# A change to a kernel

A Trainium2 kernel in Tile. Each change is traced through the code before it is run; then its result is given, and at the end why.

## The kernel

This version passes the check below. Parts that the changes do not touch are left out, as marked.

~~~python
import math
from contextlib import ExitStack
import numpy as np
import concourse.bass as bass
import concourse.tile as tile
from concourse import mybir
from concourse.masks import make_identity
from concourse._compat import with_exitstack
F32 = mybir.dt.float32
BF16 = mybir.dt.bfloat16
I32 = mybir.dt.int32
F32R = mybir.dt.float32r
AF = mybir.ActivationFunctionType
ALU = mybir.AluOpType
AX = mybir.AxisListType
PSUM = bass.MemoryType.PSUM
DRAM = bass.MemoryType.DRAM
P = 128
H, D = 16, 16
NG, HG = 4, 4
E = H * D
NE, TOP_K = 8, 2
# ... lines 23 to 36 stand in the diff
FAR_AWAY = 1 << 20
FULL, GRAN = 3, 256
def bucket_of(rel):
    rel = np.asarray(rel, np.int32)
    nb = NBUCKET // 2
    exact = nb // 2
    dist = np.abs(rel)
    large = np.log(np.maximum(dist, 1).astype(np.float32) / np.float32(exact))
    large = large / np.float32(math.log(MAX_DIST / exact)) * np.float32(nb - exact)
    large = np.minimum((np.float32(exact) + large).astype(np.int32), nb - 1)
    return (rel > 0) * nb + np.where(dist < exact, dist, large)
# ... lines 48 to 52 left out
def tile_attention_moe(
    ctx: ExitStack,
    tc: tile.TileContext,
    x: bass.AP,
    wq: bass.AP,
    wk: bass.AP,
    wv: bass.AP,
    wo: bass.AP,
    bq: bass.AP,
    kcl: bass.AP,
    kcr: bass.AP,
    bv: bass.AP,
# ... lines 65 to 77 left out
):
    nc = tc.nc
    B, N, _ = x.shape
    T = B * N
    NI = N // P
    NCH = N // CH
    IPC = CH // P
    NK = E // P
    NF = FF // P
    CAP = capacity(T)
# ... lines 88 to 91 left out
    keep = ctx.enter_context(tc.tile_pool(name="keep", bufs=1))
    dram = ctx.enter_context(tc.tile_pool(name="dram", bufs=1, space=DRAM))
    xd = dram.tile([ROWS, E + META], F32, name="xd")
    yd = dram.tile([FB0 + 1, E], F32, name="yd")
    ident = keep.tile([P, P], F32, name="ident")
    make_identity(nc, ident)
# ... lines 98 to 101 left out
    def layernorm(ypool, ys, outs, tag):
        n = len(ys)
        mv = ypool.tile([P, n, 2], F32, tag=f"mv{tag}", name="mv")
        for t, y in enumerate(ys):
# ... lines 106 to 109 left out
        nc.vector.tensor_scalar(rstd, mv[:, :, 1], EPS, None, ALU.add)
        rs = ypool.tile([P, n], F32, tag=f"rs{tag}", name="rs")
        nc.gpsimd.tensor_tensor(rs, rstd, neghalf[:, :n], ALU.pow)
        for t, (y, o) in enumerate(zip(ys, outs)):
            nc.vector.tensor_scalar(
                o, y, mv[:, t, 0:1], rs[:, t : t + 1], ALU.subtract, ALU.mult
            )
    with ExitStack() as at:
        cst = at.enter_context(tc.tile_pool(name="cst", bufs=1))
        perb = at.enter_context(tc.tile_pool(name="perb", bufs=2))
        once = at.enter_context(tc.tile_pool(name="once", bufs=1))
# ... lines 121 to 127 stand in the diff
        STEPS = NI * NCH
        UNITS = B * UB
# ... lines 130 to 141 stand in the diff
        nc.sync.dma_start(
            out=gb_ld.rearrange("p g o -> p (g o)"), in_=gru_b.to_broadcast([P, 8])
        )
        gw_ld = cst.tile([P, 2, 4], F32, name="gw_ld")
        nc.sync.dma_start(out=gw_ld.rearrange("p g o -> p (g o)"), in_=gru_w)
        gc_sb = cst.tile([P, H], F32, name="gc_sb")
        nc.sync.dma_start(out=gc_sb, in_=gru_c.to_broadcast([P, H]))
        wq_sb = cst.tile([P, NK, E], F32, name="wq_sb")
        wk_sb = cst.tile([P, NK, E], F32, name="wk_sb")
        bq_sb = cst.tile([P, NK], F32, name="bq_sb")
        bk_sb = cst.tile([P, NK], F32, name="bk_sb")
        for sb, src in ((wk_sb, wk), (wq_sb, wq)):
            for k in range(NK):
                nc.scalar.dma_start(
                    out=sb[:, k, :].rearrange("p (h d) -> p h d", d=D),
                    in_=src[k * P : (k + 1) * P, :].rearrange("p (h w) -> p h w", w=32)[
                        :, :, :D
                    ],
                )
        for h in range(H):
            k, r = divmod(h * D, P)
            nc.scalar.dma_start(
                out=bk_sb[r : r + D, k : k + 1],
                in_=kcl[8:9, h * 32 : h * 32 + D].rearrange("o d -> d o"),
            )
            nc.scalar.dma_start(
                out=bq_sb[r : r + D, k : k + 1],
                in_=bq[(h % HG) * 32 : (h % HG) * 32 + D, h // HG : h // HG + 1],
# ... lines 170 to 173 left out
        bo_sb = cst.tile([P, E], F32, name="bo_sb")
# ... lines 175 to 185 left out
        scale = 1.0 / math.sqrt(D)
# ... lines 187 to 190 left out
        gb = cst.tile([P, 2], F32, name="gb")
# ... lines 192 to 202 left out
        anti = cst.tile([P, P], F32, name="anti")
        nc.gpsimd.memset(anti, 0.0)
        nc.gpsimd.affine_select(
            out=anti, in_=anti, compare_op=ALU.not_equal, fill=1.0, base=-(P - 1),
            pattern=[[1, P]], channel_multiplier=1,
        )
        ones = cst.tile([P, P], F32, name="ones")
        nc.gpsimd.memset(ones, 1.0)
        later = cst.tile([P, P], F32, name="later")
        nc.gpsimd.memset(later, -1.0)
        nc.gpsimd.affine_select(
            out=later, in_=later, compare_op=ALU.is_gt, fill=0.0, base=0,
            pattern=[[-1, P]], channel_multiplier=1,
        )
        sel = cst.tile([4, 4, 32], F32, name="sel")
        nc.gpsimd.memset(sel, 0.0)
        nc.gpsimd.affine_select(
            out=sel, in_=sel, compare_op=ALU.not_equal, fill=1.0, base=0,
            pattern=[[-1, 4], [0, 32]], channel_multiplier=1,
        )
        rank = cst.tile([P, NE], F32, name="rank")
        nc.gpsimd.iota(
            rank, pattern=[[-1, NE]], base=NE, channel_multiplier=0,
            allow_small_or_imprecise_dtypes=True,
        )
        number = cst.tile([P, NI], F32, name="number")
        nc.gpsimd.iota(
            number, pattern=[[P, NI]], base=0, channel_multiplier=1,
# ... lines 231 to 237 stand in the diff
        nc.vector.tensor_copy(embT, pe[:H, :NBUCKET])
        strip = work.tile([H, STRIP], F32, tag="bias", name="strip")
        buckets = bucket_of(np.arange(STRIP) - EDGE)
        cuts = [0, *(np.flatnonzero(np.diff(buckets)) + 1), STRIP]
        for lo, hi in zip(cuts[:-1], cuts[1:]):
            bk = int(buckets[lo])
            nc.vector.tensor_copy(
                strip[:, int(lo) : int(hi)],
                embT[:, bk : bk + 1].to_broadcast([H, int(hi - lo)]),
            )
        back = work.tile([H, STRIP], F32, tag="bias", name="back")
        for lo, hi in zip(cuts[:-1], cuts[1:]):
            bk = int(buckets[lo])
            nc.vector.tensor_copy(
                back[:, STRIP - int(hi) : STRIP - int(lo)],
                embT[:, bk : bk + 1].to_broadcast([H, int(hi - lo)]),
            )
        nc.sync.dma_start(out=stripd, in_=back)
        blocks = dram.tile([H, P, WIN], F32, name="blocks")
# ... lines 257 to 276 stand in the diff
                "(p r c) -> p r c", p=P, c=E
            )
            r = flat.shape[1]
# ... lines 280 to 285 stand in the diff
        for t in QS:
            nc.gpsimd.tensor_copy(t[R_FAR:], pattern[R_FAR:R_ALL])
        for h in range(HP):
            for part in range(2):
                r = R_FAR + part * NI
                nc.sync.dma_start(out=pattern[r : r + NI, h, :], in_=kcr[:NI, :])
            nc.sync.dma_start(out=pattern[R_SHIFT:R_ALL, h, :], in_=kcr[8:9, :])
        for t in KS:
            nc.gpsimd.tensor_copy(t[R_FAR:], pattern[R_FAR:R_ALL])
        incl = [cst.tile([P, NE + 1, NI], F32, name=f"incl{i}") for i in range(2)]
# ... lines 296 to 298 left out
        at.enter_context(tc.manual_schedule())
        def clearing():
            for rows in (xd[:, :], yd[1:, :]):
                per, width = rows.shape[0] // P, rows.shape[1]
                spread = rows.rearrange("(p n) e -> p n e", p=P)
                for lo in range(0, per, 4):
                    n = min(4, per - lo)
                    nc.sync.dma_start(
                        out=spread[:, lo : lo + n, :],
                        in_=zero[:, :, :width].to_broadcast([P, n, width]),
                    )
                    yield
# ... lines 311 to 330 stand in the diff
                for tt in range(2):
                    for k in range(NK):
                        nc.tensor.matmul(
                            pg[:, tt, :],
                            xT[:, k, (t + tt) * P : (t + tt + 1) * P],
                            wg[:, k].rearrange("p h g -> p (h g)"),
                            start=(k == 0),
                            stop=(k == NK - 1),
                        )
                nc.vector.tensor_tensor(
                    z[:, t : t + 2].rearrange("p t h g -> p (t h) g"),
                    pg.rearrange("p t (h g) -> p (t h) g", g=2),
                    gb.unsqueeze(1).to_broadcast([P, 2 * H, 2]),
                    ALU.add,
# ... lines 345 to 443 stand in the diff
            for j in range(0, NI, 2):
                pv = bank("pv")
                pvv = pv.rearrange("p (j e) -> p j e", j=2)
                for jj in range(2):
                    for k in range(NK):
                        nc.tensor.matmul(
                            pvv[:, jj, :],
                            xT[:, k, (j + jj) * P : (j + jj + 1) * P],
                            wv_sb[:, k, :],
                            start=(k == 0),
                            stop=(k == NK - 1),
                        )
                for jj in range(2):
                    nc.vector.tensor_tensor(
                        v[:, j + jj, :, 0:D],
                        pvv[:, jj, :].rearrange("p (h d) -> p h d", h=H),
                        bv_sb.rearrange("p (h d) -> p h d", h=H),
# ... lines 461 to 466 stand in the diff
                po = bank("po")
                pov = po.rearrange("p (t e) -> p t e", t=2)
                for tt in range(2):
                    for k in range(NK):
                        nc.tensor.matmul(
                            pov[:, tt, :],
                            oD[:, k, (t + tt) * P : (t + tt + 1) * P],
                            wo_sb[:, k, :],
                            start=(k == 0),
                            stop=(k == NK - 1),
                        )
                nc.vector.tensor_tensor(
                    xt[:, t : t + 2, :E], xt[:, t : t + 2, :E], pov, ALU.add
                )
                yield
            mv = rt.tile([P, NI, 2], F32, tag="mva", name="mva")
            for t in range(NI):
                st = rt.tile([P, 6], F32, tag="sta", name="sta")
                nc.vector.bn_stats(st, xt[:, t, :E])
                nc.vector.bn_aggr(mv[:, t, :], st)
                if t % 2:
                    yield
            rstd = rt.tile([P, NI], F32, tag="rstda", name="rstda")
            nc.vector.tensor_scalar(rstd, mv[:, :, 1], EPS, None, ALU.add)
            rs = rt.tile([P, NI], F32, tag="rsa", name="rsa")
            nc.gpsimd.tensor_tensor(rs, rstd, neghalf, ALU.pow)
            yield
            yield
# ... lines 495 to 502 left out
            for t in range(0, NI, 2):
# ... lines 504 to 510 left out
                x1T = rt.tile([P, 2, NK, P], F32, tag="x1T", name="x1T")
# ... lines 512 to 522 left out
            def small(tag, *shape):
                return rt.tile([P, *shape], F32, tag=tag, name=f"{tag}{b}")
# ... lines 525 to 539 left out
            for k in range(TOP_K):
# ... lines 541 to 545 left out
                first = small(f"first{k}", NI)
# ... lines 547 to 604 left out
            ts = slice(b * NI, (b + 1) * NI)
            for k in range(TOP_K):
                nc.vector.tensor_tensor(oh[k], oh[k], place, ALU.mult)
                s = small(f"s{k}", NI)
                nc.vector.tensor_reduce(s, oh[k], AX.X, ALU.add)
                diff = small(f"diff{k}", NI)
                nc.vector.tensor_tensor(diff, fbrow, s, ALU.subtract)
                nc.vector.tensor_tensor(diff, diff, fell, ALU.mult)
                nc.vector.tensor_tensor(s, s, diff, ALU.add)
                nc.vector.tensor_copy(slot_i[k][:, ts], s)
                nc.vector.tensor_scalar(xt[:, :, M_PL + k], s, 1.0, None, ALU.add)
                nc.vector.tensor_tensor(top[k], top[k], both, ALU.mult)
                nc.vector.tensor_tensor(xt[:, :, M_W + k], top[k], stay, ALU.mult)
                yield
            nc.vector.tensor_tensor(xt[:, :, M_W], xt[:, :, M_W], fell, ALU.add)
            nc.vector.tensor_scalar(
                xt[:, :, M_TOK], number, float(b * N), None, ALU.add
            )
            yield
            for t in range(NI):
                col = b * NI + t
                for k in range(TOP_K):
                    nc.gpsimd.indirect_dma_start(
                        out=xd[:, :],
                        out_offset=bass.IndirectOffsetOnAxis(
                            ap=slot_i[k][:, col : col + 1], axis=0
                        ),
# ... lines 632 to 642 stand in the diff
                nc.sync.dma_start(
# ... lines 644 to 649 stand in the diff
                    in_=fd[b % 2][:, :, hp * HP : (hp + 1) * HP, :].rearrange(
# ... lines 651 to 713 stand in the diff
                for a in range(0, 6, 2):
                    dgb[a] = diagonal(0, a // 2)
# ... lines 716 to 755 stand in the diff
            )
        def stack_shift(u):
            nc.scalar.copy(QS[u % 3][R_SHIFT:R_ALL], STG[R_SHIFT:R_ALL])
# ... lines 759 to 777 stand in the diff
                    me.gb[j][:, :, off : off + hi - lo],
                    ALU.add,
                )
            pr = work.tile([P, HP, CH], F32, tag="pr", name=f"pr{u}_{j}", bufs=3)
            nc.scalar.activation(pr, sc, AF.Exp)
            me.pr = (me.pr if c else []) + [pr]
        def products(u, j, prs):
            b, hp = divmod(u, UB)
            for c in range(NCH):
                for h in range(HP):
                    r = (c * HP + h) * 32
                    nc.tensor.matmul(
                        o_acc[r : r + D + 1, :],
                        batches[b].v[:, j, hp * HP + h, :],
# ... lines 792 to 795 left out
        def finish(u, stage):
            b, hp = divmod(u, UB)
            me = units[u]
            if stage == 0:
                me.osb = work.tile([P, CH], F32, tag="osb", name=f"osb{u}", bufs=1)
                nc.scalar.copy(me.osb, o_acc)
                me.sums = rt.tile([P, 4 * CH // P], F32, tag="sums", name=f"sums{u}")
                for r in range(4):
                    nc.sync.dma_start(
                        out=me.sums[r * 32 : (r + 1) * 32, :],
# ... lines 806 to 809 left out
            elif stage == 1:
                nc.vector.reciprocal(me.sums, me.sums)
                me.recs = rt.tile([4, CH], F32, tag="recs", name=f"recs{u}")
                for r in range(4):
                    nc.sync.dma_start(
                        out=me.recs[r : r + 1, :].rearrange("o (p n) -> o p n", p=32),
                        in_=me.sums[r * 32 : (r + 1) * 32, :],
                    )
            else:
                pb = bank("pb")
                nc.tensor.matmul(
                    pb, sel.rearrange("p h m -> p (h m)"), me.recs, start=True, stop=True
                )
                nc.vector.tensor_tensor(me.osb, me.osb, pb, ALU.mult)
                if hp == 0:
                    batches[b].oD = once.tile([P, NK, N], F32, tag="oD", name=f"oD{b}")
                oD = batches[b].oD
                k, r0 = divmod(hp * HP * D, P)
                for c in range(NCH):
                    for h in range(HP):
                        r = (c * HP + h) * 32
                        nc.sync.dma_start(
                            out=oD[r0 + h * D : r0 + (h + 1) * D, k, c * CH : (c + 1) * CH],
                            in_=me.osb[r : r + D, :],
                        )
# ... lines 835 to 841 stand in the diff
        clear = clearing()
        for u in range(2):
            for which in range(2):
# ... lines 845 to 852 stand in the diff
                stack_shift(0)
        run_out(first)
# ... lines 855 to 900 stand in the diff
            if u and s == 2:
                finish(u - 1, 1)
# ... lines 903 to 909 stand in the diff
        tok = ex.enter_context(tc.tile_pool(name="tok", bufs=4))
        hid = ex.enter_context(tc.tile_pool(name="hid", bufs=2))
        sm = ex.enter_context(tc.tile_pool(name="sm", bufs=3))
        ps_t = ex.enter_context(tc.tile_pool(name="ps_t", bufs=2, space=PSUM))
        ps_h = ex.enter_context(tc.tile_pool(name="ps_h", bufs=4, space=PSUM))
        ps_y = ex.enter_context(tc.tile_pool(name="ps_y", bufs=2, space=PSUM))
        b1_sb = wpool.tile([P, NE + 1, NF], F32, name="b1_sb", bufs=1)
        nc.sync.dma_start(out=b1_sb, in_=b1)
        place1 = wpool.tile([P, IPC], F32, name="place1", bufs=1)
        nc.gpsimd.iota(
            place1, pattern=[[P, IPC]], base=1, channel_multiplier=1,
# ... lines 921 to 923 left out
        def load_rows(row, size, tag="xs", bufs=3):
            xs = tok.tile(
                [P, size // P, E + META], F32, tag=tag, name=f"xs{row}", bufs=bufs
            )
            nc.sync.dma_start(
                out=xs,
                in_=xd[row : row + size, :].rearrange("(t p) e -> p t e", p=P),
            )
            return xs
        def chunk(e, row, size, xs, w1_sb, w2_sb, b2_sb):
            n = size // P
            xsT = hid.tile([P, NK, CH], F32, tag="xsT", name=f"xsT{row}")
            for k in range(NK):
                pt = ps_t.tile([P, CH], F32, tag="pt", name=f"pt{row}_{k}")
# ... lines 938 to 945 left out
            for k in range(TOP_K):
                end = small(f"end{k}")
# ... lines 948 to 957 left out
            end = ends[0]
            if e < NE:
                end = small("end")
                nc.vector.tensor_tensor(end, ends[0], ends[1], ALU.add)
            dst = small("dst")
# ... lines 963 to 993 left out
            for f in range(NF):
# ... lines 995 to 1003 left out
                nc.scalar.activation(
                    hT[:, f, :size], ph[:, :size], AF.Gelu, bias=b1_sb[:, e, f : f + 1],
                    scale=1.0,
# ... lines 1007 to 1009 left out
                py = ps_y.tile([P, E], F32, tag="py", name=f"py{row}_{t}")
# ... lines 1011 to 1057 left out
        rest = CAP - FULL * CH
        ws = expert_weights(0)
        xs = load_rows(0, CH)
        for e in range(NE):
            count = nc.values_load(counts[0:1, e : e + 1])
            for c in range(FULL):
                if c < FULL - 1:
                    then = load_rows(e * CAP + (c + 1) * CH, CH)
                else:
                    then = load_rows(e * CAP + FULL * CH, rest, "xr", 1)
                    first = load_rows((e + 1) * CAP, CH)
# ... lines 1069 to 1082 left out
def laid_out(inputs):
# ... lines 1084 to 1103 left out
    laid = {
# ... lines 1105 to 1113 left out
        "gru_w": np.tile(i["gru_W"].T, (P // D, 1)),
# ... lines 1115 to 1127 left out
def kernel(**inputs):
# ... lines 1129 to 1133 left out
    args = [
        nc.dram_tensor(name, a.shape, mybir.dt.from_np(a.dtype), kind="ExternalInput").ap()
# ... lines 1136 to 1138 left out
    args.append(nc.dram_tensor("out_0_dram", shape, F32, kind="ExternalOutput").ap())
# ... lines 1140 to 1143 left out
~~~

## The check

Each version is built for the chip and then run in the instruction-level simulator with its race detector on. The run must end, and the outputs must be finite and agree with the reference within bounds. A version can fail by a data race, a semaphore race, a deadlock, NaN or inf, wrong values, a read of memory that it has not written, or a refusal by the build. The simulator fills memory that was never written with NaN and refuses most reads of bytes that still belong to an earlier tile. Tile gives a tile its slot at its first write; tiles of one tag take their slots in the order in which the code first writes them, while other ready work may be reordered; a deadlock over slots is found when the kernel is built.

## Change 1, to the kernel above

~~~diff
--- before.py
+++ after.py
@@ -23,14 +23,18 @@
 FF = 1024
 NBUCKET, MAX_DIST = 80, 200
 CH = 512
+REACH = 192
 NEAR = 2
 EDGE = (NEAR + 1) * P - 1
 STRIP = 2 * EDGE + 2
-WIN = (2 * NEAR + 1) * P
+WIN = P + 2 * REACH
+HALF = P // 2
+MWIN = (2 * NEAR + 1) * P - HALF
 FAR_ROW, SHIFT_ROW = D, D + 8
 R_FAR, R_SHIFT, R_ALL = 4 * D, 96, 97
 HP = 2
-LEAD = 20
+LEAD = 21
+SHIFT_AT = -(LEAD - 1) % 16
 EPS = 1e-5
 META = 5
 M_TOK, M_PL, M_W = E, E + 1, E + 3
@@ -121,7 +125,7 @@
         work = at.enter_context(tc.tile_pool(name="work", bufs=2))
         rt = at.enter_context(tc.tile_pool(name="rt", bufs=1))
         ps_s = at.enter_context(tc.tile_pool(name="ps_s", bufs=2, space=PSUM))
-        ps_m = at.enter_context(tc.tile_pool(name="ps_m", bufs=2, space=PSUM))
+        ps_m = at.enter_context(tc.tile_pool(name="ps_m", bufs=1, space=PSUM))
         ps_x = at.enter_context(tc.tile_pool(name="ps_x", bufs=1, space=PSUM))
         ps_o = at.enter_context(tc.tile_pool(name="ps_o", bufs=1, space=PSUM))
         UB = H // HP
@@ -130,12 +134,21 @@
         def bank(name):
             return ps_x.tile([P, CH], F32, tag="bank", name=name)
         def load_x(b):
-            xt = perb.tile([P, NI, E + META], F32, tag="xt", name=f"xt{b}")
+            xt = once.tile([P, NI, E + META], F32, tag="xt", name=f"xt{b}")
             nc.sync.dma_start(
                 out=xt[:, :, :E], in_=x[b].rearrange("(t p) e -> p t e", p=P)
             )
-            return xt
-        xt_first = load_x(0)
+            batches[b].xt = xt
+        def load_piece(b, n):
+            xp = work.tile([P, 2, E], F32, tag="xp", name=f"xp{b}_{n}")
+            nc.sync.dma_start(
+                out=xp,
+                in_=x[b, n * 2 * P : (n + 1) * 2 * P, :].rearrange(
+                    "(t p) e -> p t e", p=P
+                ),
+            )
+            return xp
+        first_pieces = [load_piece(0, n) for n in range(2)]
         emb = work.tile([NBUCKET, H], F32, tag="osb", name="emb", bufs=1)
         nc.sync.dma_start(out=emb, in_=rel)
         gb_ld = cst.tile([P, 2, 4], F32, name="gb_ld")
@@ -231,7 +244,7 @@
             allow_small_or_imprecise_dtypes=True,
         )
         stripd = dram.tile([H, STRIP], F32, name="stripd")
-        stripb = dram.tile([H, STRIP], BF16, name="stripb")
+        stripb = dram.tile([2, H, STRIP], BF16, name="stripb")
         pe = bank("pe")
         nc.tensor.transpose(pe[:H, :NBUCKET], emb, ident[:NBUCKET, :NBUCKET])
         embT = cst.tile([H, NBUCKET], F32, name="embT")
@@ -257,20 +270,32 @@
         sd = stripd[:, :]
         nc.sync.dma_start(
             out=blocks,
-            in_=bass.AP(sd.tensor, sd.offset + P, [[STRIP, H], [-1, P], [1, WIN]]),
+            in_=bass.AP(
+                sd.tensor, sd.offset + EDGE + 1 - REACH, [[STRIP, H], [-1, P], [1, WIN]]
+            ),
         )
-        strip16 = work.tile([H, STRIP], BF16, tag="biasb", name="strip16")
-        nc.vector.tensor_copy(strip16, strip)
-        nc.sync.dma_start(out=stripb, in_=strip16)
-        far = bucket_of(np.arange(NEAR * P + 1, N))
-        farn = bucket_of(-np.arange(NEAR * P + 1, N))
+        strip16 = work.tile([H, 2, STRIP], BF16, tag="biasb", name="strip16")
+        nc.vector.memset(strip16, 0.0)
+        nc.vector.tensor_copy(strip16[:, 0, : STRIP - HALF], strip[:, HALF:])
+        nc.vector.tensor_tensor(
+            strip16[:, 1, : STRIP - HALF], strip[:, : STRIP - HALF], strip[:, HALF:],
+            ALU.subtract,
+        )
+        nc.sync.dma_start(out=stripb.rearrange("a h u -> h a u"), in_=strip16)
+        far = bucket_of(np.arange(REACH + 1, N))
+        farn = bucket_of(-np.arange(REACH + 1, N))
         assert len(set(far)) == 1 and len(set(farn)) == 1
-        far_bk = (int(farn[0]), int(far[0]))
+        farb = cst.tile([P, 2, H], F32, name="farb")
+        for side, bk in enumerate((int(farn[0]), int(far[0]))):
+            nc.sync.dma_start(
+                out=farb[:, side, :], in_=rel[bk : bk + 1, :].to_broadcast([P, H])
+            )
         zero = cst.tile([P, 1, E + META], F32, name="zero")
         nc.gpsimd.memset(zero, 0.0)
         gd = [dram.tile([H, N], F32, name=f"gd{i}") for i in range(2)]
         qd = [dram.tile([2, E, N], F32, name=f"qd{i}") for i in range(2)]
         kd = [dram.tile([2, E, N], F32, name=f"kd{i}") for i in range(2)]
+        dd = [dram.tile([2, E, N // 2], F32, name=f"dd{i}") for i in range(2)]
         fd = [dram.tile([2, NI, H, N], F32, name=f"fd{i}") for i in range(2)]
         for t in fd:
             flat = t.rearrange("a j h n -> (a j h n)").rearrange(
@@ -280,6 +305,7 @@
             nc.sync.dma_start(out=flat, in_=zero[:, :, :E].to_broadcast([P, r, E]))
         QS = [cst.tile([R_ALL, HP, N], F32R, name=f"qs{i}") for i in range(3)]
         KS = [cst.tile([R_ALL, HP, N], F32R, name=f"ks{i}") for i in range(3)]
+        KD = [cst.tile([4 * D, HP, N // 2], F32R, name=f"ks_d{i}") for i in range(2)]
         STG = cst.tile([P, HP, N], F32, name="stage")
         pattern = STG
         nc.gpsimd.memset(pattern[R_FAR:], 0.0)
@@ -311,20 +337,24 @@
             nc.sync.dma_start(out=yd[0:1, :], in_=zero[0:1, 0, :E])
         class Batch:
             pass
-        def prologue(b, xt, me):
-            me.xt = xt
+        def prologue(b, pieces):
+            me = batches[b]
             xT = once.tile([P, NK, N], F32, tag="xT", name=f"xT{b}")
-            for k in range(NK):
-                for c in range(NCH):
-                    pt = bank("pt")
-                    for i in range(IPC):
+            for n in range(NI // 2):
+                pt = bank("pt")
+                ptv = pt.rearrange("p (k t n) -> p k t n", k=NK, t=2)
+                for k in range(NK):
+                    for t in range(2):
                         nc.tensor.transpose(
-                            pt[:, i * P : (i + 1) * P],
-                            xt[:, c * IPC + i, k * P : (k + 1) * P],
-                            ident,
+                            ptv[:, k, t, :], pieces[n][:, t, k * P : (k + 1) * P], ident
                         )
-                    nc.scalar.copy(xT[:, k, c * CH : (c + 1) * CH], pt)
-                    yield
+                nc.scalar.copy(
+                    xT[:, :, n * 2 * P : (n + 1) * 2 * P],
+                    pt.rearrange("p (k n) -> p k n", k=NK),
+                )
+                if n + 2 < NI // 2:
+                    pieces.append(load_piece(b, n + 2))
+                yield
             z = work.tile([P, NI, H, 2], F32, tag="z", name="z", bufs=1)
             for t in range(0, NI, 2):
                 pg = bank("pg")[:, : 4 * H].rearrange("p (t m) -> p t m", t=2)
@@ -345,99 +375,105 @@
                 )
                 yield
             z = z.rearrange("p t h g -> p (t h) g")
-            nc.gpsimd.tensor_tensor(
-                xt[:, :, :E], xt[:, :, :E], bo_sb.unsqueeze(1).to_broadcast([P, NI, E]),
-                ALU.add,
-            )
-            yield
             nc.scalar.activation(z, z, AF.Tanh, scale=0.5)
             yield
             nc.vector.tensor_scalar(z, z, 0.5, 0.5, ALU.mult, ALU.add)
-            g = rt.tile([P, NI, H], F32, tag="g", name="g")
+            g3 = rt.tile([P, NI, 3, H], F32, tag="g", name="g")
+            g = g3[:, :, 0, :]
+            za, zb = (z[:, :, i].rearrange("p (t h) -> p t h", t=NI) for i in range(2))
             nc.vector.tensor_tensor(
-                g,
-                z[:, :, 1].rearrange("p (t h) -> p t h", t=NI),
-                gc_sb.unsqueeze(1).to_broadcast([P, NI, H]),
-                ALU.mult,
-            )
-            gf = g.rearrange("p t h -> p (t h)")
-            nc.vector.scalar_tensor_tensor(gf, gf, 1.0, z[:, :, 0], ALU.subtract, ALU.mult)
-            nc.vector.tensor_scalar(gf, gf, 2.0, None, ALU.add)
+                g, zb, gc_sb.unsqueeze(1).to_broadcast([P, NI, H]), ALU.mult
+            )
+            nc.vector.scalar_tensor_tensor(g, g, 1.0, za, ALU.subtract, ALU.mult)
+            nc.vector.tensor_scalar(g, g, 2.0, None, ALU.add)
+            for side in range(2):
+                nc.vector.tensor_tensor(
+                    g3[:, :, 1 + side, :], g,
+                    farb[:, side, :].unsqueeze(1).to_broadcast([P, NI, H]), ALU.mult,
+                )
             yield
             pr = bank("pr")
-            nc.tensor.matmul(pr[:, : NI * H], anti, gf, start=True, stop=True)
+            nc.tensor.matmul(
+                pr[:, : NI * H].rearrange("p (t h) -> p t h", t=NI), anti, g,
+                start=True, stop=True,
+            )
             me.grev = rt.tile([P, NI, H], F32, tag="grev", name="grev", bufs=2)
             nc.vector.tensor_copy(me.grev.rearrange("p t h -> p (t h)"), pr[:, : NI * H])
             yield
             for c in range(NCH):
-                pt = bank("pgt")
+                pt = bank("pgt")[: 3 * H, :]
                 for i in range(IPC):
                     nc.tensor.transpose(
-                        pt[:H, i * P : (i + 1) * P], g[:, c * IPC + i, :], ident
-                    )
-                gT = work.tile([H, CH], F32, tag="qk", name="gT")
-                nc.scalar.copy(gT, pt[:H, :])
-                nc.sync.dma_start(out=gd[b % 2][:, c * CH : (c + 1) * CH], in_=gT)
-                fs = []
-                for side, bk in enumerate(far_bk):
-                    f = rt.tile([H, CH], F32, tag=("far", "x1T")[side], name="far")
-                    nc.scalar.activation(
-                        f, pt[:H, :], AF.Identity, scale=embT[:, bk : bk + 1]
-                    )
-                    fs.append(f)
-                yield
-                for side, f in enumerate(fs):
-                    parts = [
-                        work.tile([H, CH], F32, tag=f"part{i}", name="part")
-                        for i in range(2)
-                    ]
-                    nc.gpsimd.tensor_copy(parts[0].bitcast(F32R), f)
-                    nc.gpsimd.tensor_tensor(
-                        parts[1].bitcast(F32R), f, parts[0], ALU.subtract
-                    )
-                    for i in range(2):
+                        pt[:, i * P : (i + 1) * P],
+                        g3[:, c * IPC + i].rearrange("p s h -> p (s h)"),
+                        ident,
+                    )
+                gT = work.tile([3 * H, CH], F32, tag="qk", name="gT")
+                nc.scalar.copy(gT, pt)
+                part = work.tile([3 * H, CH], F32, tag="part", name="part")
+                nc.vector.tensor_copy(part.bitcast(F32R), pt)
+                rest = rt.tile([3 * H, CH], F32, tag="rest", name="rest")
+                nc.vector.tensor_tensor(rest.bitcast(F32R), pt, part, ALU.subtract)
+                nc.sync.dma_start(out=gd[b % 2][:, c * CH : (c + 1) * CH], in_=gT[:H, :])
+                for i, half in enumerate((part, rest)):
+                    for side in range(2):
                         for j in range(NI):
-                            lo, hi = ((j + NEAR + 1) * P, N) if side == 0 else (
-                                0, (j - NEAR) * P
+                            lo, hi = ((j + 1) * P + REACH, N) if side == 0 else (
+                                0, j * P - REACH
                             )
                             lo, hi = max(lo, c * CH), min(hi, (c + 1) * CH)
                             if lo < hi:
                                 nc.sync.dma_start(
                                     out=fd[b % 2][i, j, :, lo:hi],
-                                    in_=parts[i][:, lo - c * CH : hi - c * CH],
+                                    in_=half[
+                                        (1 + side) * H : (2 + side) * H,
+                                        lo - c * CH : hi - c * CH,
+                                    ],
                                 )
-                    yield
-            for m in range(NK):
+                yield
+            def halves(m):
                 for w_sb, b_sb, dst in ((wk_sb, bk_sb, kd), (wq_sb, bq_sb, qd)):
                     for c in range(NCH):
                         cs = slice(c * CH, (c + 1) * CH)
+                        ms = slice(m * P, (m + 1) * P)
                         pq = bank("pq")
                         for k in range(NK):
                             nc.tensor.matmul(
-                                pq,
-                                w_sb[:, k, m * P : (m + 1) * P],
-                                xT[:, k, cs],
-                                start=(k == 0),
-                                stop=(k == NK - 1),
+                                pq, w_sb[:, k, ms], xT[:, k, cs],
+                                start=(k == 0), stop=(k == NK - 1),
                             )
                         t = work.tile([P, CH], F32, tag="qk", name="qk")
                         nc.scalar.activation(
                             t, pq, AF.Identity, bias=b_sb[:, m : m + 1], scale=1.0
                         )
-                        parts = [
-                            work.tile([P, CH], F32, tag=f"part{i}", name="part")
-                            for i in range(2)
-                        ]
-                        nc.gpsimd.tensor_copy(parts[0].bitcast(F32R), t)
-                        nc.gpsimd.tensor_tensor(
-                            parts[1].bitcast(F32R), t, parts[0], ALU.subtract
-                        )
-                        for i in range(2):
+                        if dst is kd:
+                            dif = rt.tile([P, 2, CH // 2], F32, tag="dif", name="dif")
+                            tv = t.rearrange("p (j a n) -> p j a n", a=2, n=HALF)
+                            nc.vector.tensor_tensor(
+                                dif[:, 1, :].rearrange("p (j n) -> p j n", n=HALF),
+                                tv[:, :, 0, :], tv[:, :, 1, :], ALU.subtract,
+                            )
+                            nc.vector.tensor_copy(
+                                dif[:, 0, :].bitcast(F32R), dif[:, 1, :]
+                            )
+                            nc.vector.tensor_tensor(
+                                dif[:, 1, :].bitcast(F32R), dif[:, 1, :], dif[:, 0, :],
+                                ALU.subtract,
+                            )
                             nc.sync.dma_start(
-                                out=dst[b % 2][i, m * P : (m + 1) * P, cs], in_=parts[i]
+                                out=dd[b % 2][
+                                    :, ms, c * (CH // 2) : (c + 1) * (CH // 2)
+                                ].rearrange("a r n -> r a n"),
+                                in_=dif,
                             )
-                        me.rows = m * P if c < NCH - 1 or dst is kd else (m + 1) * P
+                        part = work.tile([P, CH], F32, tag="part", name="part")
+                        nc.gpsimd.tensor_copy(part.bitcast(F32R), t)
+                        nc.gpsimd.tensor_tensor(t.bitcast(F32R), t, part, ALU.subtract)
+                        for i, half in enumerate((part, t)):
+                            nc.sync.dma_start(out=dst[b % 2][i, ms, cs], in_=half)
                         yield
+                me.rows = (m + 1) * P
+            yield from halves(0)
             v = perb.tile([P, NI, H, D + 1], F32, tag="v", name=f"v{b}")
             me.v = v
             nc.gpsimd.memset(v[:, :, :, D : D + 1], 1.0)
@@ -461,6 +497,13 @@
                         ALU.add,
                     )
                 yield
+            yield from halves(1)
+        def add_bias(b, t):
+            xt = batches[b].xt
+            nc.gpsimd.tensor_tensor(
+                xt[:, t : t + 2, :E], xt[:, t : t + 2, :E],
+                bo_sb.unsqueeze(1).to_broadcast([P, 2, E]), ALU.add,
+            )
         def epilogue(b, me):
             xt, oD = me.xt, me.oD
             for t in range(0, NI, 2):
@@ -632,11 +675,12 @@
                         in_=xt[:, t, :],
                         in_offset=None,
                     )
-                yield
+                    yield
         batches = [Batch() for _ in range(B)]
         units = [Batch() for _ in range(UNITS)]
         def load_unit(u, which):
             b, hp = divmod(u, UB)
+            assert batches[b].rows >= (hp + 1) * HP * D
             src, order = ((kd[b % 2], (0, 1, 0, 1)), (qd[b % 2], (0, 0, 1, 1)))[which]
             for r, part in enumerate(order):
                 rows = src[part, hp * HP * D : (hp + 1) * HP * D, :]
@@ -644,6 +688,12 @@
                     out=STG[r * D : (r + 1) * D, :, :],
                     in_=rows.rearrange("(h d) n -> d h n", d=D),
                 )
+                if not which:
+                    rows = dd[b % 2][part, hp * HP * D : (hp + 1) * HP * D, :]
+                    nc.sync.dma_start(
+                        out=STG[R_FAR + r * D : R_FAR + (r + 1) * D, :, : N // 2],
+                        in_=rows.rearrange("(h d) n -> d h n", d=D),
+                    )
             if which:
                 nc.sync.dma_start(
                     out=STG[R_FAR : R_FAR + 2 * NI, :, :],
@@ -651,63 +701,102 @@
                         "a j h n -> (a j) h n"
                     ),
                 )
-                biasb = work.tile([P, HP, WIN], BF16, tag="biasb", name=f"biasb{u}")
-                sd = stripb[:, :]
-                nc.sync.dma_start(
-                    out=biasb,
-                    in_=bass.AP(
-                        sd.tensor, sd.offset + hp * HP * STRIP,
-                        [[1, P], [STRIP, HP], [1, WIN]],
-                    ),
-                )
+                biasb = work.tile([P, HP * 2 * MWIN + HALF], BF16, tag="biasb", name=f"biasb{u}")
+                view = biasb[:, : HP * 2 * MWIN].rearrange(
+                    "p (h a u) -> p h a u", h=HP, a=2
+                )
+                sd = stripb[:, :, :]
+                for a in range(2):
+                    nc.sync.dma_start(
+                        out=view[:, :, a, :],
+                        in_=bass.AP(
+                            sd.tensor, sd.offset + (a * H + hp * HP) * STRIP,
+                            [[1, P], [STRIP, HP], [1, MWIN]],
+                        ),
+                    )
+                nc.gpsimd.memset(view[:HALF, :, :, :HALF], 0.0)
+                nc.gpsimd.memset(view[HALF:, :, :, MWIN - HALF :], 0.0)
                 units[u].biasb = biasb
         def stack(u, which):
             dst, n = ((KS, R_FAR), (QS, R_FAR + 2 * NI))[which]
             nc.gpsimd.tensor_copy(dst[u % 3][:n], STG[:n])
+            if not which:
+                nc.gpsimd.tensor_copy(KD[u % 2], STG[R_FAR:, :, : N // 2])
         def load_bias(u):
-            b, hp = divmod(u, UB)
+            hp = u % UB
             bias = work.tile([P, HP, WIN], F32, tag="bias", name=f"bias{u}")
             nc.sync.dma_start(
                 out=bias,
                 in_=blocks[hp * HP : (hp + 1) * HP, :, :].rearrange("h p u -> p h u"),
             )
-            gates = work.tile([P, HP, N], F32, tag="gates", name=f"gates{u}")
+            units[u].bias, units[u].gates, units[u].gb = bias, {}, {}
+        SPLIT = 3
+        def load_gates(u, which):
+            b, hp = divmod(u, UB)
+            lo, hi = (near(0)[0], near(SPLIT - 1)[1]) if which == 0 else (
+                near(SPLIT)[0], near(NI - 1)[1]
+            )
+            gates = rt.tile([P, HP, hi - lo], F32, tag=f"gates{which}", name=f"gates{u}")
             gr = gd[b % 2][:, :]
             nc.sync.dma_start(
                 out=gates,
-                in_=bass.AP(gr.tensor, gr.offset + hp * HP * N, [[0, P], [N, HP], [1, N]]),
-            )
-            units[u].bias, units[u].gates, units[u].gb = bias, gates, {}
+                in_=bass.AP(
+                    gr.tensor, gr.offset + hp * HP * N + lo, [[0, P], [N, HP], [1, hi - lo]]
+                ),
+            )
+            units[u].gates[which] = lo, gates
         def near(j):
-            return max(j - NEAR, 0) * P, min(j + NEAR + 1, NI) * P
+            return max(j * P - REACH, 0), min((j + 1) * P + REACH, N)
         def gate_biases(u, j):
             me = units[u]
             lo, hi = near(j)
-            off = lo - (j - NEAR) * P
+            off = lo - (j * P - REACH)
+            at, gates = me.gates[int(j >= SPLIT)]
             gb_ = work.tile([P, HP, WIN], F32, tag="gb", name=f"gb{u}_{j}", bufs=3)
             nc.gpsimd.tensor_tensor(
                 gb_[:, :, off : off + hi - lo],
                 me.bias[:, :, off : off + hi - lo],
-                me.gates[:, :, lo:hi],
+                gates[:, :, lo - at : hi - at],
                 ALU.mult,
             )
             me.gb[j] = gb_
         def diagonal(u, i):
             b, hp = divmod(u, UB)
             dg = work.tile([P, HP, P], BF16, tag="dgb", name=f"dgb{u}_{i}", bufs=5)
-            nc.gpsimd.tensor_tensor(
-                dg,
-                anti.unsqueeze(1).to_broadcast([P, HP, P]),
-                batches[b].grev[:, i, hp * HP : (hp + 1) * HP]
-                .unsqueeze(2)
-                .to_broadcast([P, HP, P]),
-                ALU.mult,
-            )
+            for h in range(HP):
+                n = hp * HP + h
+                nc.vector.tensor_scalar(
+                    dg[:, h, :], anti, batches[b].grev[:, i, n : n + 1], None, ALU.mult
+                )
             return dg
         dgb = {}
-        def maxima(m):
+        def half_scores(m, a):
             u, n = divmod(m, STEPS)
             i, h = divmod(n, HP)
+            me = units[u]
+            lo, hi = max(i - NEAR, 0), min(i + NEAR + 1, NI)
+            pm = ps_m.tile([P, NI, HALF], F32, tag=f"pm{a}", name=f"pm{a}")
+            if a:
+                rows, keys = R_FAR, KD[u % 2][:, h, :].rearrange("p (j n) -> p j n", n=HALF)
+            else:
+                rows = R_SHIFT
+                keys = KS[u % 3][:R_SHIFT, h, :].rearrange("p (j n) -> p j n", n=P)[:, :, HALF:]
+            nc.tensor.matmul(
+                pm, QS[u % 3][:rows, h, i * P : (i + 1) * P], keys, start=True, stop=False
+            )
+            at = (h * 2 + a) * MWIN + (lo - i + NEAR) * P
+            nc.tensor.matmul(
+                pm[:, lo:hi, :],
+                dgb[m - h][:, h, :],
+                me.biasb[:, at : at + (hi - lo) * P].rearrange("p (j n) -> p j n", n=P)[
+                    :, :, :HALF
+                ],
+                start=False,
+                stop=True,
+            )
+            return pm
+        def max_first(m):
+            u, n = divmod(m, STEPS)
             me = units[u]
             ahead = m + 6
             if m == 0:
@@ -716,40 +805,35 @@
             if ahead % 2 == 0 and ahead < UNITS * STEPS:
                 dgb[ahead] = diagonal(ahead // STEPS, ahead % STEPS // HP)
             if n == 0:
-                me.mh = rt.tile([P, HP, NI, NCH], F32, tag="mh", name=f"mh{u}", bufs=2)
-            qs, ks = QS[u % 3], KS[u % 3]
-            for kc in range(NCH):
-                lo = max(i - NEAR, kc * IPC)
-                hi = min(i + NEAR + 1, (kc + 1) * IPC)
-                pm = ps_m.tile([P, CH], F32, tag="pm", name="pm")
-                nc.tensor.matmul(
-                    pm,
-                    qs[:R_SHIFT, h, i * P : (i + 1) * P],
-                    ks[:R_SHIFT, h, kc * CH : (kc + 1) * CH],
-                    start=True,
-                    stop=(hi <= lo),
-                )
-                if hi > lo:
-                    nc.tensor.matmul(
-                        pm[:, (lo - kc * IPC) * P : (hi - kc * IPC) * P],
-                        dgb[m - h][:, h, :],
-                        me.biasb[:, h, (lo - i + NEAR) * P : (hi - i + NEAR) * P],
-                        start=False,
-                        stop=True,
-                    )
-                nc.vector.tensor_reduce(me.mh[:, h, i, kc : kc + 1], pm, AX.X, ALU.max)
-            if n == STEPS - 1:
-                me.mr = rt.tile([P, HP * NI], F32, tag="mr", name=f"mr{u}", bufs=2)
-                nc.vector.tensor_reduce(
-                    me.mr, me.mh.rearrange("p h i c -> p (h i) c"), AX.X, ALU.max,
-                    negate=True,
-                )
+                me.mh = rt.tile([P, HP, NI], F32, tag="mh", name=f"mh{u}", bufs=2)
+            me.over = rt.tile([P, CH], F32, tag="over", name="over")
+            nc.scalar.activation(
+                me.over, half_scores(m, 1).rearrange("p j n -> p (j n)"), AF.Relu
+            )
+        def max_second(m):
+            units[m // STEPS].rest = half_scores(m, 0)
+        def max_fold(m):
+            u, n = divmod(m, STEPS)
+            i, h = divmod(n, HP)
+            me = units[u]
+            nc.vector.tensor_tensor_reduce(
+                out=me.over,
+                in0=me.rest.rearrange("p j n -> p (j n)"),
+                in1=me.over,
+                scale=1.0,
+                scalar=-3.0e38,
+                op0=ALU.add,
+                op1=ALU.max,
+                accum_out=me.mh[:, h, i : i + 1],
+            )
         def shift(u):
             me = units[u]
             pmr = bank("pmr")
-            nc.tensor.transpose(pmr[: HP * NI, :P], me.mr, ident)
+            nc.tensor.transpose(
+                pmr[: HP * NI, :P], me.mh.rearrange("p h i -> p (h i)"), ident
+            )
             row = rt.tile([HP * NI, P], F32, tag="row", name=f"row{u}", bufs=2)
-            nc.scalar.copy(row, pmr[: HP * NI, :P])
+            nc.scalar.mul(row, pmr[: HP * NI, :P], -1.0)
             nc.sync.dma_start(
                 out=STG[R_SHIFT:R_ALL].rearrange("o h (i q) -> o (h i) q", q=P),
                 in_=row,
@@ -759,19 +843,22 @@
         def scores(u, j, c):
             me = units[u]
             qs, ks = QS[u % 3], KS[u % 3]
-            sc = ps_s.tile([P, HP, CH], F32, tag="sc", name=f"sc{u}_{j}")
+            me.sc = ps_s.tile([P, HP, CH], F32, tag="sc", name=f"sc{u}_{j}")
             for h in range(HP):
                 nc.tensor.matmul(
-                    sc[:, h, :],
+                    me.sc[:, h, :],
                     ks[:, h, j * P : (j + 1) * P],
                     qs[:, h, c * CH : (c + 1) * CH],
                     start=True,
                     stop=True,
                 )
+        def exps(u, j, c):
+            me = units[u]
+            sc = me.sc
             lo, hi = near(j)
             lo, hi = max(lo, c * CH), min(hi, (c + 1) * CH)
             if lo < hi:
-                off = lo - (j - NEAR) * P
+                off = lo - (j * P - REACH)
                 nc.vector.tensor_tensor(
                     sc[:, :, lo - c * CH : hi - c * CH],
                     sc[:, :, lo - c * CH : hi - c * CH],
@@ -835,7 +922,7 @@
         def run_out(gen):
             for _ in gen:
                 pass
-        first = prologue(0, xt_first, batches[0])
+        first = prologue(0, first_pieces)
         batches[0].rows = 0
         while batches[0].rows < P:
             next(first)
@@ -845,8 +932,13 @@
                 load_unit(u, which)
                 stack(u, which)
         load_bias(0)
+        for which in range(2):
+            load_gates(0, which)
         for m in range(LEAD):
-            maxima(m)
+            max_first(m)
+            max_second(m)
+            if m < LEAD - 1:
+                max_fold(m)
             next(first, None)
             if m == STEPS:
                 shift(0)
@@ -855,46 +947,68 @@
         for j in range(2):
             gate_biases(0, j)
         G = UNITS * STEPS
-        fill = iter(())
-        def chain(b):
+        fills = []
+        def end(b):
             if b:
                 yield from epilogue(b - 1, batches[b - 1])
+                yield
+                yield
+            load_x(b)
+            for _ in range(4):
+                yield
+            for t in range(0, NI, 2):
+                add_bias(b, t)
+                yield
+        def begin(b):
             if b + 1 < B:
-                xt = load_x(b + 1)
-                for _ in range(6):
-                    yield
-                yield from prologue(b + 1, xt, batches[b + 1])
+                batches[b + 1].rows = 0
+                pieces = [load_piece(b + 1, n) for n in range(2)]
+                yield
+                yield
+                yield from prologue(b + 1, pieces)
         for g in range(G + 7):
             u, s = divmod(g, STEPS)
             j, c = divmod(s, NCH)
             b, sb = divmod(g, UB * STEPS)
+            m = g + LEAD
             if g < G:
                 if sb == 8:
-                    fill = chain(b)
-                for which, at_ in enumerate((3, 7)):
+                    for f in fills:
+                        assert next(f, None) is None
+                    fills = [end(b), begin(b)]
+                for which, at_ in enumerate((1, 5)):
                     if u + 2 < UNITS:
                         if s == at_:
                             load_unit(u + 2, which)
                         if s == at_ + 3:
                             stack(u + 2, which)
-                if s == 8 and u + 1 < UNITS:
-                    load_bias(u + 1)
+                if u + 1 < UNITS:
+                    if s == 8:
+                        load_bias(u + 1)
+                    for which, at_ in enumerate((9, 12)):
+                        if s == at_:
+                            load_gates(u + 1, which)
                 scores(u, j, c)
+                if m < G:
+                    max_first(m)
+                if m <= G:
+                    max_fold(m - 1)
+                exps(u, j, c)
             if c == 0 and 0 < g <= G:
                 pu, pj = (u, j - 1) if j else (u - 1, NI - 1)
                 products(pu, pj, prs)
             if c == 1 and g < G:
                 prs = units[u].pr
             if g < G:
+                if m < G:
+                    max_second(m)
                 if c == 0:
                     gu, gj = divmod(g // 2 + 2, NI)
                     if gu < UNITS:
                         gate_biases(gu, gj)
-                if g + LEAD < G:
-                    maxima(g + LEAD)
-                if s == STEPS - LEAD % STEPS and u + 1 < UNITS:
+                if s == SHIFT_AT and u + 1 < UNITS:
                     shift(u + 1)
-                if s == STEPS - LEAD % STEPS + 2 and u + 1 < UNITS:
+                if s == SHIFT_AT + 2 and u + 1 < UNITS:
                     stack_shift(u + 1)
             if u and s == 0:
                 finish(u - 1, 0)
@@ -903,7 +1017,9 @@
             if u and s == 5:
                 finish(u - 1, 2)
             next(clear, None)
-            next(fill, None)
+            for f in fills[g % 2 :] + fills[: g % 2]:
+                if next(f, run_out) is not run_out:
+                    break
         run_out(epilogue(B - 1, batches[B - 1]))
     with ExitStack() as ex:
         wpool = ex.enter_context(tc.tile_pool(name="wpool", bufs=2))
~~~

### Trace

1. The diff, in order.
 - Constants: REACH=192, WIN=128+384=512, HALF=64, MWIN=640-64=576, LEAD=21, SHIFT_AT=(-20)%16=12.
 - Pools: `ps_m` goes to one slot with tags pm0 and pm1; `xt` moves to `once`; tags `xp` and `part` are new.
 - Strips: `stripb` [2,H,STRIP], `strip16`, `blocks` offset, `farb`.
 - Staging: `dd`, `KD`, prologue by pieces, `g3`, `rest`, `dif`, `halves`.
 - Loads: `load_unit` writes STG rows 64..127, biasb has a 64-element tail, gates are split at 3, `diagonal` moves to Vector.
 - Maxima: split into `max_first`, `max_second` and `max_fold`, with tag `over` in `rt` (bufs=1).
 - Loop: `scores`/`exps` are split and two fill generators run.

2. PSUM. `sc` is [128,2,512] fp32, two banks, times 2 slots = 4. pm0 and pm1 are 8*64*4 = 2048 bytes, one bank each. `bank` and `o_acc` add 2. The total is 8 of 8, so it fits.

3. Is REACH=192 far enough for a constant bucket? With nb=40 and exact=20, bucket 39 needs log(d/20)/log(10)*20 >= 19, so d >= 179. The closest far pair is at 193. For key tile j, near covers jP-192..(j+1)P+192, and fd starts exactly outside it. `blocks` starts at 383+1-192=192; its indices run from 65 to 703, below 768.

4. Does the maxima bias count far rows twice? biasb row p stands for query iP+127-p. Key tile i-2 is far for query offsets >= 64, that is rows < 64, and `view[:HALF, :, :, :HALF]` is zeroed. Key tile i+2 sits at u=512..575 and rows >= 64 are zeroed. Both match fd. For h=1, a=1 the slice ends at 3*576+640=2368, the tile's width, but `[:, :, :HALF]` stops the read at 2303, so the unwritten tail is not read. The largest strip index is 127+575=702, below 704, with `memset` behind it.

5. The operands of the half scores. `dif` is first half minus second, split into two parts; KD rows 0..63 use the order (0,1,0,1) and QS uses (0,0,1,1). All four products appear. Far rows are equal for both halves of a tile and cancel. KD is filled by `stack(u, 0)` from STG rows 64..127 before any maxima of that unit: units 0 and 1 in the first loop, later ones at s=4 with first use at s=11. QS and biasb arrive at s=8 and s=5.

6. STG row 96 is now also written by the dd load. Loads run at s=1 and are copied at s=4; the shift row is written at s=12 and copied at s=14. In the lead-in the loads precede `shift(0)` at m=16. There is no overlap.

7. Gates. Part 0 covers 0..576, part 1 covers 192..1024. Tile j=2 ends at 576 and j=3 starts at 192. At s=9 `load_gates(u+1, 0)` takes the one slot of `gates0`; the last part-0 read for unit u is j=2, called at g//2+2=8u+2, s=0. At s=12 part 1 is taken; the last j=7 call is at s=10. Next unit's j=0 call is at s=12, after part 0. These slots close.

8. The generators. `begin` has about 33 yields. Sharing every second step from sb=8, it ends near 74, while `load_unit` of the next batch comes at sb=97, so `rows` suffices. `oD` of the next batch is first written at sb=21; the epilogue reads the old one in its first four turns, from sb=8 to about 15. `load_x` comes after the epilogue's last printed use of `xt`. The left-out yields are not counted here.

9. Are all folds done before `shift(u+1)`? At s=12 the fold reaches 16u+12+20=16u+32, past 16u+31. The last one, m=G, folds G-1. The count closes.

10. Which `over` does a fold read? In the lead-in the order is first, second, fold, with m=20 left unfolded. At g=0 the loop runs `max_first(m)` with m=21, which executes `me.over = rt.tile(...)` on units[1], then `max_fold(m - 1)`, which reads `me.over` of units[20//16]=units[1]. That is over(21), paired with rest(20). The bound is therefore built from two different (i,h) steps. Does that make the output wrong? The result is only a per-query shift, the same for every key, divided out by the ones column's sums. Only an error near 88 would overflow or vanish; the input sizes are not printed, so this stays possible, not certain.

11. The same pair at a unit edge. At g=11, m=32: `max_first(32)` makes a new `over` for units[2] and writes it with Relu. Then `max_fold(31)` works on units[1].over, which is over(31), as `in1` and as `out`. So over(31) is still to be read and written when the code first writes over(32).

12. How many slots are there? `me.over = rt.tile([P, CH], F32, tag="over", name="over")` has no bufs and `rt` has bufs=1. over(32) needs the slot that over(31) frees only after fold(31), which stands later in the code. Inside a unit this does not arise, because fold(m-1) uses the new tile; at m=16 in the lead-in fold(15) precedes. The first conflict is m=32, then every 16 steps.

13. Can other ready work be moved up to free it? fold(31) depends on rest(31) from the previous trip and on over(31), not on over(32), so separate Scalar and Vector queues alone would not close a cycle. However, `at.enter_context(tc.manual_schedule())` covers this region, which points to the written order being kept. In that order the allocation waits for a release behind it.

14. `tensor_tensor_reduce` reads one PSUM tensor and one SBUF tensor, within the one-PSUM-input limit the Trainium skill gives in its PSUM page. All its tiles are fp32. The F32R writes land in SBUF.

15. SBUF: KD adds 8192 bytes, biasb 4352, `over`, `rest`, `dif` and `xp` about 10 KiB, `g` 1 KiB. `xt` gives back about 8.2 KiB, gates 5 KiB, and part, far, bias and gb about 11 KiB. The net change is small.

16. Weighing. The slot cycle on `over` at m=32 is met first, at build, if the written order binds. If it does not, the mispaired shift of step 10 is probably harmless and the kernel would pass. The forecast is a deadlock over the `over` slot.

Verdict before the run: it deadlocks (chance of passing: 36 in 100).

### Result

The version produced NaN or inf.

~~~text
NonfiniteError: sums2_2362 has 10 nonfinite elements, 1.953125%
~~~

## Trying a fix

Step 10 found it. The message's 10 elements are 1.953125% of 512, the size of one 32-by-16 DMA into `sums2`: scattered queries of unit 2 with a mispaired shift. A repair must fold step m-1 before `max_first(m)` rebinds `me.over`.

~~~diff
--- before.py
+++ after.py
@@ -990,8 +990,8 @@
                             load_gates(u + 1, which)
                 scores(u, j, c)
+                if m <= G:
+                    max_fold(m - 1)
                 if m < G:
                     max_first(m)
-                if m <= G:
-                    max_fold(m - 1)
                 exps(u, j, c)
             if c == 0 and 0 < g <= G:
~~~

Each fold now finds its own `over` and `rest`, as in the lead-in, and the single `over` slot is released before the next `Relu` claims it. `max_second(m)` still follows the fold that frees `pm0`, and m = G still folds the last step. No space is added. The remaining risk is a fault that the early stop hid in later units, batches or the epilogue. Chance of passing: 82 in 100.

The patched version passed the check.

The run confirms that folding before `max_first(m)` cures the fault; the patched version was not run on a chip. It gives up no part of the change.

Three readings in the cause go too far. "must fold" is too strong, since a handle kept per step would also pair the tiles. "scattered" is not in the message. "DMA into `sums2`" is unsettled: `in_=me.sums[r * 32 : (r + 1) * 32, :]` moves 512 elements out as well.

## Why change 1 failed

The rule is that a fold needs `rest` and `over` of one step, because their sum is a maximum only within one score row. Before the change, `maxima(m)` did a whole step in one call. At the unit edge `out=me.over` also left the sum of `rest(30)` and over(31) in over(31) for fold(31). Whether exponentials overflowed or all vanished, making `reciprocal` infinite, is not settled. A chip would compute the same wrong shift (not run), because the fault is in the written program.

The trace in hindsight. Step 10 found the exchange, with the right example over(21) and rest(20), but left its effect open because the shift cancels, and step 16 set it aside as "probably harmless". Cancelling needs the exponentials to stay in range, which nothing printed assures once the bound mixes score rows.

Step 11 missed that over(31) is not intact at fold(31): at g=10, fold(30) has already written its own sum there. Running g=10 and g=11 by hand would have shown it.

The second half of step 13, and step 16 after it, assumed that written order across engines could close a cycle on the one `over` slot. The first half of step 13 held the refutation: fold(31) on Vector needs nothing from the Scalar write of over(32), so that write only waits for the fold. The failing version was built and ran until the nonfinite value.

Step 8 counts about 33 yields in `begin`; the printed lines give 27 (2+4+4+3+2+4+4+4). Its conclusion that `rows` suffices stands.

To carry over. When a pipelined split keeps a tile in an attribute, run one steady trip and one unit edge to see which step's tile each call reads, in-place outputs included. A softmax shift cancels only while its exponentials neither overflow nor all vanish.
